# A change to a kernel

A Trainium2 kernel in Tile for eight cores. Each change is traced through the code before it is run; then its result is given, and at the end why.

## The inputs

From the reference program:

~~~python
kernel_name = 'mk_cond_resid_d2_seqx_r4_062244'
~~~

The reference program's inputs, by name, type and shape, before any split over the cores:

~~~text
x: bfloat16 [8, 512, 256]
cond_1024: bfloat16 [8, 256]
L0_cond_Wx: bfloat16 [256, 1024]
L0_cond_Wh: bfloat16 [256, 1024]
L0_cond_b: bfloat16 [1024]
L1_cond_w_W: bfloat16 [512, 512]
L1_cond_w_b: bfloat16 [512]
L1_cond_wx_W: bfloat16 [256, 256]
L1_cond_wx_b: bfloat16 [256]
L1_cond_wh_W: bfloat16 [256, 256]
L1_cond_wh_b: bfloat16 [256]
~~~

## The kernel

This version passes the check below.

~~~python
from contextlib import ExitStack
import numpy as np
from concourse import bass, mybir
from concourse.masks import make_identity
BF = mybir.dt.bfloat16
F32 = mybir.dt.float32
I32 = mybir.dt.int32
ACT = mybir.ActivationFunctionType
ALU = mybir.AluOpType
AX = mybir.AxisListType
ET = mybir.EngineType
T, D = 512, 256
L = 8
N = T // L
SWEEPS = 3
G0 = 3
TOL = 2.0 ** -8
GROUPS = [list(range(8))]
def input_shard_spec():
    return {
        "x": (("core_a", "core_b", "hbm"), None, None),
        "cond_1024": (("core_a", "core_b", "hbm"), None),
    }
def kernel(tc, ins, outs):
    nc = tc.nc
    out = outs[0]
    x, cond = ins["x"], ins["cond_1024"]
    with ExitStack() as es:
        pool = es.enter_context(tc.sbuf_pool(name="const", bufs=1))
        sb = es.enter_context(tc.sbuf_pool(name="work", bufs=3))
        ps = es.enter_context(tc.psum_pool(name="ps", bufs=1))
        xt = pool.tile([128, 4, D], BF, name="xt")
        wx0 = pool.tile([128, 2, 1024], BF, name="wx0")
        wh0 = pool.tile([128, 2, 1024], BF, name="wh0")
        w1 = pool.tile([128, 4, 512], BF, name="w1")
        wx1 = pool.tile([128, 2, 256], BF, name="wx1")
        wh1 = pool.tile([128, 2, 256], BF, name="wh1")
        rowsA = pool.tile([128, 128], BF, name="rowsA")
        rowsB = pool.tile([128, 128], BF, name="rowsB")
        ct = pool.tile([128, 2], BF, name="ct")
        idt = pool.tile([128, 128], BF, name="idt")
        warm = pool.tile([128, 1], F32, name="warm")
        zeros = pool.tile([128, 128], BF, name="zeros")
        nc.vector.memset(rowsA[:], 0.0)
        nc.vector.memset(zeros[:], 0.0)
        make_identity(nc, idt[:])
        nc.gpsimd.memset(rowsB[:], 0.0)
        row = lambda a: a.rearrange("(m p) -> m p", p=128)
        with tc.manual_schedule(engines={ET.SP, ET.Activation}):
            def columns(w, n, m, e):
                cols = slice(m * 128, e * 128)
                nc.sync.dma_start(out=w[:, :, cols], in_=ins[n].rearrange("(k p) m -> p k m", p=128)[:, :, cols])
            nc.scalar.activation(warm[:], zeros[:, 0:1], ACT.Sigmoid)
            xj = x[0].rearrange("(p j) d -> p j d", j=4)
            nc.sync.dma_start(out=xt[:, 0:2], in_=xj[:, 0:2])
            columns(wx0, "L0_cond_Wx", 6, 8)
            nc.sync.dma_start(out=rowsA[0:8, :], in_=row(ins["L0_cond_b"]))
            columns(wx0, "L0_cond_Wx", 0, 2)
            columns(wx0, "L0_cond_Wx", 4, 6)
            columns(wh0, "L0_cond_Wh", 6, 8)
            columns(wx0, "L0_cond_Wx", 2, 4)
            columns(wh0, "L0_cond_Wh", 0, 2)
            columns(wh0, "L0_cond_Wh", 2, 4)
            nc.sync.dma_start(out=xt[:, 2:4], in_=xj[:, 2:4])
            columns(wh0, "L0_cond_Wh", 4, 6)
            nc.sync.dma_start(out=rowsB[0:4, :], in_=row(ins["L1_cond_w_b"]))
            nc.sync.dma_start(out=rowsB[4:6, :], in_=row(ins["L1_cond_wh_b"]))
            nc.sync.dma_start(out=rowsB[6:8, :], in_=row(ins["L1_cond_wx_b"]))
            nc.sync.dma_start(out=w1[:], in_=ins["L1_cond_w_W"].rearrange("(k p) m -> p k m", p=128))
            nc.sync.dma_start(out=wx1[:], in_=ins["L1_cond_wx_W"].rearrange("(k p) m -> p k m", p=128))
            nc.sync.dma_start(out=wh1[:], in_=ins["L1_cond_wh_W"].rearrange("(k p) m -> p k m", p=128))
        with nc.allow_non_contiguous_dma(reason="256 values"):
            nc.gpsimd.dma_start(out=ct[:], in_=cond[0].rearrange("(k p) -> p k", p=128))
        ones = pool.tile([128, 1], BF, name="ones")
        nc.gpsimd.memset(ones[:], 1.0)
        xT = pool.tile([128, 2, L, N], BF, name="xT")
        xW = pool.tile([128, L, 8, N], BF, name="xW")
        ind = pool.tile([128, 8, 128], BF, name="ind")
        HB, GH, CB = ([None] + [pool.tile([128, 2, N + 2], BF, name=f"{n}{p}") for p in range(1, SWEEPS + 1)]
                      for n in ("HB", "GH", "CB"))
        START, END = slice(1, N + 1), slice(2, N + 2)
        PIECES = [(0, 2), (2, 1), (3, 1), (4, 1), (5, 1), (6, 1), (7, 1)]
        Y = [pool.tile([n * N, D], BF, name=f"Y{s}") for s, n in PIECES]
        every = [pool.tile([n * N, 8, D], BF, name=f"every{s}") for s, n in PIECES]
        bA = pool.tile([128, 8], F32, name="bA")
        mx = pool.tile([1, 1], F32, name="mx")
        mxs = pool.tile([1, 8], F32, name="mxs")
        sl = lambda m: slice(m * 128, (m + 1) * 128)
        GATE = {"g": 6, "i": 0, "f": 2, "o": 4}
        def mm(dst, w, rhs):
            nc.tensor.matmul(dst, w, rhs, start=False, stop=True, skip_group_check=True)
        def inject(dst, src, w=None):
            nc.tensor.matmul(dst, idt[:] if w is None else w, src, start=True, stop=False, skip_group_check=True)
        with tc.manual_schedule(engines={ET.PE, ET.Activation, ET.DVE, ET.Pool}):
            nc.vector.tensor_copy(ind[:], idt[:, 0:8].unsqueeze(2).to_broadcast([128, 8, 128]))
            for p in range(1, SWEEPS + 1):
                nc.gpsimd.memset(CB[p][:, :, 1:2], 0.0)
            ys = [pool.tile([128, 2, 2, N], BF, name=f"y{s}") for s, n in PIECES[:-1]]
            lasts = {n: pool.tile([128, 2, 2, N], BF, name=f"last_{n}") for n in ("x2", "zh", "ut")}
            for y in [*ys[1:], *lasts.values()]:
                nc.gpsimd.memset(y[:, :, 1], 0.0)
            wt = ps.tile([128, 128], F32, name="wt", tag="o")
            for i in range(18):
                nc.tensor.matmul(wt[:], zeros[:], zeros[:], start=True, stop=True)
            tps, halves = {}, (slice(0, 2), slice(2, 4))
            def x_turn(i):
                if i == 1:
                    both = ps.tile([128, 2, 2, 128], BF, name="tp1", tag="t")
                for k in range(2):
                    tps[i, k] = both[:, k] if i == 1 else ps.tile([128, 2, 128], BF, name=f"tp0{k}", tag="ft"[k])[:]
                    for j in range(2):
                        nc.tensor.transpose(tps[i, k][:, j], xt[:, 2 * i + j, k * 128:(k + 1) * 128], idt[:])
            def x_copy(i, engines, ks=(0, 1), hss=(0, 1)):
                js = halves[i]
                for hs in hss:
                    for k in ks:
                        eng = nc.vector.tensor_copy if engines[k] == "v" else nc.scalar.copy
                        eng(xT[:, k, hs * 4 + js.start:hs * 4 + js.stop, :],
                            tps[i, k].rearrange("p j (c h) -> p h j c", h=2)[:, hs])
            x_turn(0)
            x_copy(0, "vs")
            blocks = {}
            def x_block(key, steps, ms, tag):
                blocks[key] = ps.tile([128, len(ms), len(steps), N], F32, name="pt", tag=tag), steps, ms[0]
            def x_bias(key, ms):
                pt, steps, m0 = blocks[key]
                inject(pt[:, ms[0] - m0:ms[-1] + 1 - m0], ind[:, ms[0]:ms[-1] + 1, 0:len(steps) * N], rowsA[:])
            def x_part(key, ms, bias=True):
                if bias:
                    x_bias(key, ms)
                pt, steps, m0 = blocks[key]
                for k in range(2):
                    for m in ms:
                        nc.tensor.matmul(pt[:, m - m0], wx0[:, k, sl(m)], xT[:, k, steps[0]:steps[-1] + 1, :],
                                         start=(bias is False and k == 0 and m == ms[0]), stop=(k == 1), skip_group_check=True)
            def evac(eng, key, ms=None, es=None):
                pt, steps, m0 = blocks[key]
                ms, es = ms or range(m0, m0 + pt.shape[1]), es or range(len(steps))
                m, e = slice(ms[0], ms[-1] + 1), slice(es[0], es[-1] + 1)
                dst = xW[:, steps[0] + e.start:steps[0] + e.stop, m, :].rearrange("p s m c -> p m s c")
                src = pt[:, ms[0] - m0:ms[-1] + 1 - m0, e, :]
                if eng == "b":
                    bias = bA[:, m].unsqueeze(2).unsqueeze(3).to_broadcast([128, len(ms), len(es), N])
                    nc.vector.tensor_tensor(dst, src, bias, ALU.add)
                else:
                    (nc.vector.tensor_copy if eng == "v" else nc.scalar.copy)(dst, src)
            COLS = {n: range(m, m + 2) for n, m in GATE.items()}
            IF, OG = range(0, 4), range(4, 8)
            E0, E1 = range(0, 1), range(1, 2)
            def direct(s, gates, bias=True):
                for n in gates:
                    if (n, s) not in blocks:
                        x_block((n, s), [s], COLS[n], n)
                    x_part((n, s), COLS[n], bias)
            def beside(tick, place):
                match tick, place:
                    case 0, "c":
                        evac("v", ("g", 1))
                    case 0, "th":
                        evac("s", ("i", 1))
                        evac("s", ("o", 1))
                    case 0, "h":
                        evac("v", "o0")
                        evac("v", ("f", 1))
                        evac("v", "g0")
                    case 1, "o":
                        x_part("if0", COLS["f"])
                        x_block("og2", [4, 5], OG, "z")
                        x_part("og2", COLS["o"], False)
                        x_turn(1)
                        x_part("og2", COLS["g"], False)
                    case 1, "sf":
                        evac("s", "if0")
                        x_copy(1, "vs", [1], [0])
                    case 1, "c":
                        x_copy(1, "vs", [0])
                        x_block("if2", [4, 5], IF, "QP")
                        x_part("if2", IF, False)
                        direct(2, "gifo")
                    case 1, "th":
                        evac("s", ("g", 2))
                        evac("s", ("i", 2))
                    case 1, "h":
                        evac("v", ("f", 2))
                        evac("v", ("o", 2))
                        x_copy(1, "vv", [1], [1])
                        evac("b", "og2", es=E0)
                    case 2, "pe":
                        direct(3, "gifo")
                        x_block("og3", [6, 7], OG, "R")
                        x_part("og3", OG)
                    case 2, "so":
                        evac("s", ("g", 3))
                        evac("s", ("i", 3))
                    case 2, "c":
                        evac("v", ("f", 3))
                        evac("v", ("o", 3))
                    case 2, "h":
                        evac("b", "og2", es=E1)
                        evac("b", "if2", es=E0)
                    case 3, "pe":
                        x_block("if3", [6, 7], IF, "t")
                        x_part("if3", IF, False)
                    case 3, "so":
                        evac("s", "og3", es=E0)
                    case 3, "c":
                        evac("b", "if2", es=E1)
                    case 3, "th":
                        evac("s", "og3", es=E1)
                    case 3, "h":
                        evac("b", "if3", es=E0)
                        evac("b", "if3", es=E1)
                    case 6, "so":
                        for B in (*HB[1:], *GH[1:]):
                            nc.gpsimd.tensor_copy(B[:, :, 1:2], ct[:].unsqueeze(2))
            def inject_gate(n, s):
                bank = ps.tile([128, 2, N], F32, name=f"p{n}", tag=n)
                inject(bank[:], xW[:, s, GATE[n]:GATE[n] + 2, :])
                return bank
            def inject_r():
                R = ps.tile([128, 2, N], F32, name="R", tag="R")
                inject(R[:], ind[:, 0:2, 0:N], rowsB[:])
                return R
            tile = lambda name: sb.tile([128, 2, N], BF, name=name)
            steps = []
            st = (None, None, None)
            for p in range(SWEEPS):
                if p > 0:
                    st = tuple(B[p][:, :, START] for B in (HB, CB, GH))
                for s in range(L):
                    if s == L - 1:
                        new = tuple(B[p + 1][:, :, END] for B in (HB, CB, GH))
                    else:
                        new = tuple(tile(n)[:] for n in ("hn", "cn", "gn"))
                    if p == 0 and s < G0:
                        new = (new[0], new[1], None)
                    steps.append((s, st, new, p == SWEEPS - 1, p > 0 or s >= G0))
                    st = new
            gap = {i: (B, sb.tile([128, 2, N - 1], BF, name=f"dd{i}"), sb.tile([128, 2, N - 1], BF, name=f"d2{i}"))
                   for i, B in enumerate((HB, CB, GH))}
            def gap_diff(i):
                B, dd, _ = gap[i]
                nc.vector.tensor_tensor(dd[:], B[SWEEPS - 1][:, :, 2:N + 1], B[SWEEPS][:, :, 2:N + 1], ALU.subtract)
            def gap_square(i):
                _, dd, d2 = gap[i]
                nc.vector.tensor_tensor(d2[:], dd[:], dd[:], ALU.mult)
            HELD = len(PIECES) - 3
            def store(eng, q):
                s, n = PIECES[q]
                for e in range(n):
                    eng.dma_start(out=out.rearrange("r (c s) d -> s c r d", s=L)[s + e], in_=every[q][e * N:(e + 1) * N])
            def send(cc, q):
                inc = cc.remote_dma_broadcast_einops(every[q][:], Y[q][:], remote_sem=cc.sems[q], repeat="R p d -> S p R d")
                cc.wait_inc(cc.sems[q], inc, acquire=[every[q][:]])
                if q != HELD:
                    store(nc.sync, q)
            gt0 = {}
            x_block("g0", [0], COLS["g"], "QP")
            x_block("if0", [0], IF, "R")
            x_block("o0", [0], COLS["o"], "z")
            first = (("g", "g0"), ("i", "if0"), ("o", "o0"))
            for n, key in first:
                x_bias(key, COLS[n])
            bt = ps.tile([128, 8], BF, name="bt", tag="o")
            nc.tensor.transpose(bt[:], rowsA[0:8, :], idt[:8, :8])
            nc.vector.tensor_copy(bA[:], bt[:])
            for n, key in first:
                if n == "o":
                    for a in "gi":
                        x_block((a, 1), [1], COLS[a], a)
                        x_bias((a, 1), COLS[a])
                x_part(key, COLS[n], None)
                gt0[n] = tile(f"s{n}")
                nc.scalar.activation(gt0[n][:], blocks[key][0][:, 0:2, 0, :], ACT.Tanh if n == "g" else ACT.Sigmoid)
            direct(1, "gi", None)
            direct(1, "of")
            nt = len(steps)
            with tc.collective(replica_groups=GROUPS, shared_outs=[e[:] for e in every] + [mxs[:]], sems=len(PIECES) + 1) as cc:
                banks = x2 = pend = R = None
                copies, parts = [], [None, None]
                def product(dst, w, rhs):
                    for m in range(2):
                        for k in range(2):
                            mm(dst[:, m], w(k, m), rhs[:, k])
                RX, RG = (lambda k, m: w1[:, k, sl(m)]), (lambda k, m: w1[:, 2 + k, sl(m)])
                ZX, ZG = (lambda k, m: w1[:, k, sl(2 + m)]), (lambda k, m: w1[:, 2 + k, sl(2 + m)])
                QG, PX = (lambda k, m: wh1[:, k, sl(m)]), (lambda k, m: wx1[:, k, sl(m)])
                def emit_y(s, between=lambda: None):
                    q = next(i for i, (a, n) in enumerate(PIECES) if a + n - 1 == s) if any(a + n - 1 == s for a, n in PIECES) else None
                    if q is None:
                        between()
                        return
                    n = PIECES[q][1]
                    tp = ps.tile([128, D], BF, name="tpo", tag="f" if s == L - 2 else "t")
                    for k in range(2):
                        if k == 1:
                            between()
                        nc.tensor.transpose(tp[:, k * 128:(k + 1) * 128], ys[q][:, k], idt[:])
                    def copy():
                        (nc.vector.tensor_copy if s == L - 2 else nc.scalar.copy)(Y[q][:], tp[0:n * N])
                        send(cc, q)
                    copies.append(copy)
                for tick in range(nt):
                    gru = tick > 0 and steps[tick - 1][4]
                    s, (h, c, _), (hn, cn, _), _, _ = steps[tick]
                    if h is None:
                        gt = gt0
                    else:
                        gt = {}
                        for n in "gifo":
                            if n == "o":
                                beside(tick, "o")
                            product(banks[n], lambda k, m: wh0[:, k, sl(GATE[n] + m)], h)
                        for n in "gifo":
                            gt[n] = tile(f"s{n}")
                            nc.scalar.activation(gt[n][:], banks[n][:], ACT.Tanh if n == "g" else ACT.Sigmoid)
                            if n == "f":
                                beside(tick, "sf")
                    while copies:
                        copies.pop()()
                    beside(tick, "pe")
                    beside(tick, "so")
                    if pend is not None:
                        pend()
                        pend = None
                    if c is None:
                        nc.vector.tensor_tensor(cn, gt["i"][:], gt["g"][:], ALU.mult)
                    else:
                        t1, t2 = tile("t1"), tile("t2")
                        nc.vector.tensor_tensor(t1[:], gt["i"][:], gt["g"][:], ALU.mult)
                        nc.vector.tensor_tensor(t2[:], gt["f"][:], c, ALU.mult)
                        nc.vector.tensor_tensor(cn, t1[:], t2[:], ALU.add)
                    beside(tick, "c")
                    if gru:
                        s1, (_, _, g), (_, _, gn), emit, _ = steps[tick - 1]
                        if R is None:
                            R = inject_r()
                        product(R, RX, x2)
                        QP = ps.tile([128, 4, N], F32, name="QP", tag="QP")
                        inject(QP[:], ind[:, 4:8, 0:N], rowsB[:])
                        product(QP[:, 2:4], PX, x2)
                        if g is not None:
                            product(R, RG, g)
                            product(QP, QG, g)
                        Z = ps.tile([128, 2, N], F32, name="Z", tag="z")
                        inject(Z[:], ind[:, 2:4, 0:N], rowsB[:])
                        product(Z, ZX, x2)
                        if g is not None:
                            product(Z, ZG, g)
                        beside(tick, "z")
                        rr = tile("rr")
                        nc.scalar.activation(rr[:], R[:], ACT.Sigmoid)
                        R = None
                    th = tile("th")
                    nc.scalar.activation(th[:], cn, ACT.Tanh)
                    beside(tick, "th")
                    if gru:
                        z = tile("z")
                        nc.scalar.activation(z[:], Z[:], ACT.Sigmoid)
                        rq = tile("rq")
                        nc.vector.tensor_tensor(rq[:], rr[:], QP[:, 0:2], ALU.mult)
                    def add_rq():
                        mm(QP[:, 2:4], idt[:], rq[:])
                    if gru and tick == G0 + 1:
                        add_rq()
                    if tick + 1 < nt:
                        banks = {n: blocks[n, tick + 1][0][:, :, 0, :] if tick < 3 else inject_gate(n, steps[tick + 1][0]) for n in "gifo"}
                    if gru:
                        R = inject_r()
                    if tick > 1 and steps[tick - 2][3]:
                        if tick == nt - 1:
                            add_rq()
                            emit_y(steps[tick - 2][0])
                        else:
                            emit_y(steps[tick - 2][0], add_rq)
                    elif gru and tick != G0 + 1:
                        add_rq()
                    nc.vector.tensor_tensor(hn, gt["o"][:], th[:], ALU.mult)
                    if steps[tick][4]:
                        x2n = tile("x2") if tick + 1 < nt else lasts["x2"][:, :, 0]
                        nc.vector.tensor_tensor(x2n[:, :], xT[:, :, s, :], hn, ALU.add)
                    beside(tick, "h")
                    if gru:
                        tm = tile("tm")
                        nc.scalar.activation(tm[:], QP[:, 2:4], ACT.Tanh)
                        u = tile("u")
                        nc.vector.tensor_scalar(u[:], z[:], -1.0, 1.0, ALU.mult, ALU.add)
                        zh = None
                        if g is not None:
                            zh = tile("zh")
                            nc.vector.tensor_tensor(zh[:], z[:], g, ALU.mult)
                        def pend(u=u, tm=tm, zh=zh, gn=gn, x2=x2, s1=s1, emit=emit):
                            if zh is None:
                                nc.vector.tensor_tensor(gn, u[:], tm[:], ALU.mult)
                                return
                            ut = tile("ut")
                            nc.vector.tensor_tensor(ut[:], u[:], tm[:], ALU.mult)
                            parts[:] = zh, ut
                            nc.vector.tensor_tensor(gn, zh[:], ut[:], ALU.add)
                            if emit:
                                q = [i for i, (a, n) in enumerate(PIECES) if a <= s1][-1]
                                first, n = PIECES[q]
                                (nc.vector if s1 == L - 2 else nc.gpsimd).tensor_tensor(ys[q][:, :, s1 - first], x2[:, :], gn, ALU.add)
                    if steps[tick][4]:
                        x2 = x2n
                while copies:
                    copies.pop()()
                pend()
                _, (_, _, g), (_, _, gn), _, _ = steps[-1]
                product(R, RX, x2)
                P, Q, Z = (ps.tile([128, 2, N], F32, name=n, tag=t) for n, t in (("P", "o"), ("Q", "QP"), ("Z", "z")))
                inject(P[:], ind[:, 6:8, 0:N], rowsB[:])
                product(R, RG, parts[0])
                inject(Q[:], ind[:, 4:6, 0:N], rowsB[:])
                product(R, RG, parts[1])
                rr, z, rq, tm, u = (tile(n) for n in ("rr", "z", "rq", "tm", "u"))
                nc.scalar.activation(rr[:], R[:], ACT.Sigmoid)
                product(P, PX, x2)
                product(Q, QG, g)
                inject(Z[:], ind[:, 2:4, 0:N], rowsB[:])
                product(Z, ZX, x2)
                product(Z, ZG, g)
                nc.scalar.activation(z[:], Z[:], ACT.Sigmoid)
                gap_diff(0)
                gap_diff(1)
                nc.vector.tensor_tensor(rq[:], rr[:], Q[:], ALU.mult)
                emit_y(L - 2)
                yt = [ps.tile([128, 128], F32, name=f"yt{k}", tag="gi"[k]) for k in range(2)]
                for k in range(2):
                    nc.tensor.matmul(yt[k][:], lasts["x2"][:, k], idt[:], start=True, stop=False, skip_group_check=True)
                mm(P[:], idt[:], rq[:])
                nc.scalar.activation(tm[:], P[:], ACT.Tanh)
                gap_square(0)
                copies.pop()()
                nc.vector.tensor_scalar(u[:], z[:], -1.0, 1.0, ALU.mult, ALU.add)
                zh, ut = (lasts[n][:, :, 0] for n in ("zh", "ut"))
                nc.vector.tensor_tensor(zh, z[:], g, ALU.mult)
                for k in range(2):
                    mm(yt[k][:], lasts["zh"][:, k], idt[:])
                nc.vector.tensor_tensor(ut, u[:], tm[:], ALU.mult)
                for k in range(2):
                    mm(yt[k][:], lasts["ut"][:, k], idt[:])
                nc.vector.tensor_tensor(gn, zh, ut, ALU.add)
                nc.scalar.copy(Y[-1][:, 0:128], yt[0][0:N])
                store(nc.scalar, HELD)
                nc.vector.tensor_copy(Y[-1][:, 128:], yt[1][0:N])
                send(cc, len(PIECES) - 1)
                gap_diff(2)
                gap_square(1)
                gap_square(2)
                sums = ps.tile([1, 3, N - 1], F32, name="sums", tag="t")
                for i in range(3):
                    for k in range(2):
                        nc.tensor.matmul(sums[:, i], ones[:], gap[i][2][:, k], start=(k == 0), stop=(k == 1), skip_group_check=True)
                nc.vector.tensor_reduce(mx[:], sums[:], AX.XY, ALU.max)
                inc = cc.remote_dma_broadcast_einops(mxs[:], mx[:], remote_sem=cc.sems[-1], repeat="R p f -> S p (R f)")
                cc.wait_inc(cc.sems[-1], inc, acquire=[mxs[:]])
            top = pool.tile([1, 1], F32, name="top")
            nc.vector.tensor_reduce(top[:], mxs[:], AX.X, ALU.max)
            v = nc.values_load(top[0:1, 0:1].bitcast(I32), min_val=0, max_val=2 ** 31 - 1)
            with tc.If(v > int(np.float32(D * TOL ** 2).view(np.int32)), preferred_fallthrough_block=False):
                xo = pool.tile([128, 2, T], BF, name="xo")
                wo = pool.tile([128, 8, T], BF, name="wo")
                yo = pool.tile([128, 2, T], BF, name="yo")
                nc.vector.tensor_copy(xo[:].rearrange("p k (c s) -> p k s c", s=L), xT[:])
                for m in range(8):
                    nc.vector.tensor_copy(wo[:, m].rearrange("p (c s) -> p s c", s=L), xW[:, :, m])
                one = lambda name, n=2: pool.tile([128, n, 1], BF, name=name)
                h, c, g = one("h1"), one("c1"), one("g1")
                nc.vector.tensor_copy(h[:], HB[1][:, :, 1:2])
                nc.vector.tensor_copy(g[:], HB[1][:, :, 1:2])
                nc.vector.memset(c[:], 0.0)
                xi, wi, gs, gg, t1, t2, th, x2, fu, rq, tm, dl, yi = (
                    one(f"o{i}", n) for i, n in enumerate((2, 8, 6, 2, 2, 2, 2, 2, 4, 2, 2, 2, 2)))
                with tc.For_i(0, T, 1) as i:
                    nc.vector.tensor_copy(xi[:], xo[:, :, bass.ds(i, 1)])
                    nc.vector.tensor_copy(wi[:], wo[:, :, bass.ds(i, 1)])
                    A = ps.tile([128, 8, 1], F32, name="A", tag="i")
                    inject(A[:], wi[:])
                    for m in range(8):
                        for k in range(2):
                            mm(A[:, m], wh0[:, k, sl(m)], h[:, k])
                    nc.scalar.activation(gs[:], A[:, 0:6], ACT.Sigmoid)
                    nc.scalar.activation(gg[:], A[:, 6:8], ACT.Tanh)
                    nc.vector.tensor_tensor(t1[:], gs[:, 0:2], gg[:], ALU.mult)
                    nc.vector.tensor_tensor(t2[:], gs[:, 2:4], c[:], ALU.mult)
                    nc.vector.tensor_tensor(c[:], t1[:], t2[:], ALU.add)
                    nc.scalar.activation(th[:], c[:], ACT.Tanh)
                    nc.vector.tensor_tensor(h[:], gs[:, 4:6], th[:], ALU.mult)
                    nc.vector.tensor_tensor(x2[:], xi[:], h[:], ALU.add)
                    G = ps.tile([128, 8, 1], F32, name="G", tag="R")
                    inject(G[:], ind[:, :, 0:1], rowsB[:])
                    for m in range(2):
                        for k in range(2):
                            mm(G[:, 4 + m], wh1[:, k, sl(m)], g[:, k])
                            mm(G[:, 6 + m], wx1[:, k, sl(m)], x2[:, k])
                            for j in (m, 2 + m):
                                mm(G[:, j], w1[:, k, sl(j)], x2[:, k])
                                mm(G[:, j], w1[:, 2 + k, sl(j)], g[:, k])
                    nc.scalar.activation(fu[:], G[:, 0:4], ACT.Sigmoid)
                    nc.vector.tensor_tensor(rq[:], fu[:, 0:2], G[:, 4:6], ALU.mult)
                    mm(G[:, 6:8], idt[:], rq[:])
                    nc.scalar.activation(tm[:], G[:, 6:8], ACT.Tanh)
                    nc.vector.tensor_tensor(dl[:], g[:], tm[:], ALU.subtract)
                    nc.vector.tensor_tensor(dl[:], dl[:], fu[:, 2:4], ALU.mult)
                    nc.vector.tensor_tensor(g[:], tm[:], dl[:], ALU.add)
                    nc.vector.tensor_tensor(yi[:], x2[:], g[:], ALU.add)
                    nc.vector.tensor_copy(yo[:, :, bass.ds(i, 1)], yi[:])
                again = [pool.tile([128, 8, D], BF, name=f"again{j}") for j in range(4)]
                for j in range(4):
                    tp = ps.tile([128, D], BF, name="tp2", tag="t")
                    for k in range(2):
                        nc.tensor.transpose(tp[:, k * 128:(k + 1) * 128], yo[:, k, j * 128:(j + 1) * 128], idt[:])
                    nc.scalar.copy(xt[:, j], tp[:])
                with tc.collective(replica_groups=GROUPS, shared_outs=[a[:] for a in again], sems=4) as cc:
                    for j in range(4):
                        inc = cc.remote_dma_broadcast_einops(again[j][:], xt[:, j], remote_sem=cc.sems[j], repeat="R p d -> S p R d")
                        cc.wait_inc(cc.sems[j], inc, acquire=[again[j][:]])
                        nc.sync.dma_start(out=out.rearrange("r (j p) d -> j p r d", j=4)[j], in_=again[j][:])
~~~

## The check

Each version is built for the chip and then run in the instruction-level simulator with its race detector on. The run must end, and the outputs must be finite and agree with the reference within bounds. A version can fail by a data race, a semaphore race, a deadlock, NaN or inf, wrong values, a read of memory that it has not written, or a refusal by the build. The simulator fills memory that was never written with NaN and refuses most reads of bytes that still belong to an earlier tile. Tile gives a tile its slot at its first write; tiles of one tag take their slots in the order in which the code first writes them, while other ready work may be reordered; a deadlock over slots is found when the kernel is built. The race detector takes semaphore waits and drains, with what follows from them, as order. Queue order serves between TensorE's matmuls and transposes, except in the row-tile case below; on another engine it does not order a compute instruction's write after an earlier compute instruction's read, whatever the distance. It also counts as data races, when nothing orders them, two engines on one PSUM bank and 32-partition quadrant, reads included; two matmuls from different row tiles of one tiling mode into one bank and quadrant; and two Pool instructions in which different Q7 cores both read or both write the same 16 partitions, the cores being counted from each operand's start partition. A wait on an engine's compute instruction covers its earlier compute instructions. Most reads of SBUF or PSUM bytes last written under another tensor's name are refused, padding included.

## Change 1, to the kernel above

~~~diff
--- before.py
+++ after.py
@@ -53,6 +53,8 @@
             nc.scalar.activation(warm[:], zeros[:, 0:1], ACT.Sigmoid)
             xj = x[0].rearrange("(p j) d -> p j d", j=4)
             nc.sync.dma_start(out=xt[:, 0:2], in_=xj[:, 0:2])
+            xq = pool.tile([128, D], BF, name="xq")
+            nc.sync.dma_start(out=xq[:].rearrange("(c e) d -> c e d", e=2), in_=x[0].rearrange("(c q e) d -> q c e d", q=4, e=2)[0])
             columns(wx0, "L0_cond_Wx", 6, 8)
             nc.sync.dma_start(out=rowsA[0:8, :], in_=row(ins["L0_cond_b"]))
             columns(wx0, "L0_cond_Wx", 0, 2)
~~~

### Trace

1. The diff has one hunk with two additions. The first allocates `xq`, [128, 256] BF, in the `const` pool (bufs=1, default tag `xq`). The second is an SP-queue `dma_start` into all of `xq`, reading part of `x[0]`, placed after the `xt[:, 0:2]` load and before the first `columns(wx0, ...)`. No PSUM bank, explicit semaphore, loop index or existing tile name is altered.

2. Source indices. T = 512, q = 4 and e = 2 give c = 64, so `x[0].rearrange("(c q e) d -> q c e d", q=4, e=2)[0]` is [64, 2, 256]. Row = 8c + 2q + e with q = 0: c = 0 gives rows 0, 1; c = 32 gives rows 256, 257; c = 63 gives rows 504, 505. All lie below 512, so the read is in bounds. Each c covers 512 contiguous elements, or 1 KiB. The DRAM strides are 2048, 256 and 1.

3. Destination indices. `xq[:].rearrange("(c e) d -> c e d", e=2)` is [64, 2, 256] with partition = 2c + e: c = 0 gives 0, 1; c = 32 gives 64, 65; c = 63 gives 126, 127. Shapes agree, both sides are BF if the input is bf16, and the counts are 32768 elements each. A cast would be barred on SP, but the existing `xt` load of the same `x[0]` into a BF tile on the same queue fixes the dtype pairing.

4. Does the destination break the partition rule? The Trainium skill, in DMA: Bandwidth & Descriptors, states that an SBUF-side pattern whose non-leading dim steps whole partitions builds and runs but applies that step inside the partition's row. Taken literally, dim e here steps one partition, and e = 1 would land 512 bytes past `xq`'s row start, in a neighbouring tile. This is the riskiest access of the change.

5. Testing that against this exact view: the steps are [2 rows, 64], [1 row, 2], [1, 256]. Since 2 rows = 2 × 1 row, the first two dims are one run of 128 partitions at one row per step. The view only splits the partition dim without reordering it, unlike the page's transposed example `(k p) f -> p k f`. Folded, it is [1 row, 128], [1, 256], which takes partitions from dim 0 alone. The source folds to [2048, 64], [1, 512] with the same element order. Whether the builder folds the destination is not shown on the printed lines; unfolded, the data would stray or the operand be refused. This remains a risk rather than a proven fault.

6. Who reads `xq`? No later line names it, neither `x_turn`, which transposes `xt`, nor anything in the fallback. So no moved read and no unwritten read arises. The tile is in a bufs=1 pool under its own tag and is allocated once, so no slot wait can form.

7. Ordering on SP: could the extra DMA disturb its neighbours? The loads before and after write `xt` and `wx0`, which are different tiles. `x` is an input only read here, and two reads of DRAM do not conflict. Tile supplies the completion wait for each consumer from its own dependency; queue order is not relied on. The new DMA only delays the `wx0`, `rowsA` and later loads in time. Values stay the same.

8. Descriptors and space. Folded slow dims 128 and 64 both divide by 16, so k = 16, with about eight 512-byte destination rows per engine, far below 65,535. SBUF growth is 512 bytes per partition, small against about 208 KiB usable. The `out` and `every` buffers keep their shapes. Both concern checks close on these counts.

9. Does the manual schedule object to a tile allocated inside the block? `tile()` only names the tile, and its slot comes at the DMA's first write. `ys` and `lasts` are likewise created inside a later manual block, and that order produces no cycle here, because `xq`'s write waits on nothing earlier.

10. Weighing: values, races and slots are untouched because `xq` is dead data. The one exposure is the split partition view of step 4. What narrows it is the contiguous stepping in step 5, which names exactly partitions 0 to 127 in order and stays within `xq`. The forecast is a narrow pass; the alternative is a refusal or stray write at that DMA.

Verdict before the run: it passes the check (chance of passing: 56 in 100).

### Result

The version read memory that it had not written, or went out of bounds.

~~~text
concourse.bass_interp.WorkerFailure: Worker process crashed during simulation: 1 (exit code 1), 2 (exit code 1), 3 (exit code 1), 4 (exit code 1), 5 (exit code 1), 6 (exit code 1), 7 (exit code 1), 8 (exit code 1)
Worker 1 raised ValueError: xq_126: access pattern [[512, 64], [1, 512]] at element offset 0, with 2-byte elements, spans bytes [0, 1024) of each partition, counted from the tensor's first byte there, but the tensor's bytes there are [0, 512). On trn2 a run past the end does not wrap into the next partition: it lands on whatever is allocated after the tensor in the same one. Keep the access inside the tensor, or allocate one tensor that covers the whole range
(The other workers' errors are in this exception's `raised`, and on stderr.)
~~~

## Trying a fix

Step 4 found this fault: the refused pattern [[512, 64], [1, 512]] on `xq` spans bytes [0, 1024) where the row ends at 512, because `e` became part of the run. One DMA per `e` keeps the layout and leaves each destination only `c` and `d`.

~~~diff
--- before.py
+++ after.py
@@ -55,5 +55,6 @@
             nc.sync.dma_start(out=xt[:, 0:2], in_=xj[:, 0:2])
             xq = pool.tile([128, D], BF, name="xq")
-            nc.sync.dma_start(out=xq[:].rearrange("(c e) d -> c e d", e=2), in_=x[0].rearrange("(c q e) d -> q c e d", q=4, e=2)[0])
+            for e in range(2):
+                nc.sync.dma_start(out=xq[:].rearrange("(c e) d -> e c d", e=2)[e], in_=x[0].rearrange("(c q e) d -> q c e d", q=4, e=2)[0][:, e])
             columns(wx0, "L0_cond_Wx", 6, 8)
             nc.sync.dma_start(out=rowsA[0:8, :], in_=row(ins["L0_cond_b"]))
~~~

Each destination becomes 64 partitions at a step of two rows with a run of 256 elements, exactly the row's 512 bytes, and the source has the same [64, 256] shape. Together the two DMAs fill partitions 0 to 127 once, in the intended order. The new risk is the two-partition step in dim 0, to which the message did not object, and one more DMA on SP. No consumer depends on either, so a pass is likely. Chance of passing: 88 in 100.

The patched version passed the check.

The run confirms that the two DMAs stay inside `xq` and that the rest of the kernel passes beside them; the patched version was not run on a chip. The patch cures the fault and keeps both the load and its layout, at the price of a second DMA on SP. No printed line reads `xq`, so the pass does not test the values loaded there.

## Why change 1 failed

The Trainium skill's page DMA: Bandwidth & Descriptors gives the rule that decides the case: the partition of an SBUF-side DMA operand comes from dim 0 alone, and every later step runs along the same partition, past the tensor's end if the run is too long. Before the change the printed loads kept to it: the load of `xt[:, 0:2]` steps `j` inside the partition's own row.

The fault would be real on a chip too: the skill reports, measured on trn2, that such a DMA builds, runs and writes into whatever follows in the partition. Here the odd partitions of `xq` would stay unfilled, and 512 bytes beyond the tile would be overwritten on the 64 even partitions. Which tile lies there is not printed, and this kernel was not run on a chip.

The trace in hindsight. Step 4 reached the cause and the right rule. Step 5 then set it aside as "a risk rather than a proven fault". It granted that the fold was not shown, yet went on as if the split partition dim would be folded back, and called the case unlike the page's `(k p) f -> p k f`.

The rule is not limited to transposed views: it covers any SBUF-side pattern whose non-leading dim steps whole partitions, and `e` does that. The shapes also allowed a merge in the other direction, of `e` with `d`, which is the one that took place.

Step 8 built on the fold, with 128 as the slow dim and "512-byte destination rows"; the lowered pattern has 64 and runs of 1024 bytes. The factor 16 still divides 64. Step 3's partition list and step 10's "stays within `xq`" describe the intended view, not the lowered one.

Step 7's "Values stay the same" and step 10's claim that values and races are untouched because `xq` is dead data rest on the same fold: the lowered write leaves `xq` and can overwrite bytes of another tile that is read.

Steps 2 and 6 hold: the source rows are in bounds, and no later line reads `xq`. The patched version keeps that source and fills the same partitions that step 3 lists, through dim 0.

To carry over. When a DMA's SBUF side is a rearrange that splits the partition dim, check that every dim after the first steps inside one partition's row, and compare the run length in bytes with the tile's bytes per partition; do not count on the split being folded back.
